# A change to a kernel

A Trainium2 kernel in raw Bass. Each change is traced through the code before it is run; then its result is given, and at the end why.

## The inputs

The reference program's inputs, by name, type and shape:

~~~text
x: float32 [8, 256, 256]
ctx_2048: float32 [8, 77, 512]
mask_BxS2_ik0: int32 [8, 77]
mask_BxS2_if0: int32 [8, 77]
L0_xattn_b: float32 [1]
L0_ffn_gate_w: float32 [256, 8]
L0_ffn_Wg: float32 [8, 256, 704]
L0_ffn_Wu: float32 [8, 256, 704]
L0_ffn_Wd: float32 [8, 704, 256]
L0_ffn_Sg: float32 [256, 352]
L0_ffn_Su: float32 [256, 352]
L0_ffn_Sd: float32 [352, 256]
L1_xattn_W_in: float32 [256, 256]
L1_xattn_b_in: float32 [256]
L1_xattn_g_res: float32 [256]
L1_xattn_g_init: float32 [512]
L1_ffn_gate_w: float32 [32, 256]
L1_ffn_e_bias: float32 [32]
L1_ffn_up_w: float32 [32, 128, 256]
L1_ffn_down_w: float32 [32, 256, 128]
L1_ffn_shared_up_w: float32 [512, 256]
L1_ffn_shared_down_w: float32 [256, 512]
~~~

## The kernel

This version passes the check below. Parts that the changes do not touch are left out, as marked.

~~~python
from contextlib import ExitStack
import numpy as np
# ... lines 3 to 9 stand in the diff
ALU = mybir.AluOpType
ACT = mybir.ActivationFunctionType
AX = mybir.AxisListType
P = 128
B, S, D = 8, 256, 256
NT = B * S // P
NG = NT // 4
KV = 77
NH, DH = 8, 32
E0, I0, IS0 = 8, 704, 352
E1 = 32
# ... lines 21 to 33 stand in the diff
CL = CI + P
CT = CL + 77
CT2 = CT + 77
# ... lines 37 to 47 stand in the diff
    eps = np.float32(0.001)
    dt = -np.log(-np.expm1(-eps), dtype=np.float32)
    a = np.exp(-dt, dtype=np.float32)
    b = np.exp(-eps, dtype=np.float32)
    j = np.arange(KV)
    gap = j[None, :] - j[:, None]
    low = np.where(gap >= 0, np.float64(a) ** np.maximum(gap, 0), 0.0) * np.float64(b)
    c[:KV, CL:CL + KV] = np.where(low < 1e-37, 0.0, low)
    c[:KV, CT:CT + KV] = gap >= 0
    t = np.arange(S)
    for k in range(2):
        c[:, CT2 + k * S:CT2 + (k + 1) * S] = (np.arange(P)[:, None] + k * P) <= t[None, :]
# ... lines 60 to 71 stand in the diff
        self.sem, self.count, self.items, self.met = sem, 0, [], {}
    def __call__(self, fn, *after, sig=True):
        for w in after:
            if w is None:
                continue
            sem, value = w
            if self.met.get(sem.name, 0) < value:
                self.met[sem.name] = value
                self.items.append((None, sem, value))
        self.items.append((fn, self.sem if sig else None, 1))
        if sig:
            self.count += 1
        return (self.sem, self.count)
    def wait(self, w):
        sem, value = w
        if self.met.get(sem.name, 0) < value:
            self.met[sem.name] = value
            self.items.append((None, sem, value))
    def dma(self, fn, sem, value, *after):
        self(fn, *after, sig=False)
        self.items[-1] = (fn, sem, 16)
        return (sem, value)
    def issue(self, eng):
        for fn, sem, value in self.items:
            if fn is None:
                eng.wait_ge(sem, value)
            else:
                ins = fn(eng)
                if sem is not None:
                    ins.then_inc(sem, value)
def build(nc, x, ctxt, mask, plT, b0, gate0, w0, w0s, winT, b_in, g_res, g_init, gate1, e_bias, w1, consts, out):
    xd = x.rearrange("b (s p) d -> p (b s) d", p=P)
    od = out.rearrange("b (s p) d -> p (b s) d", p=P)
# ... lines 105 to 110 stand in the diff
        def sb(name, shape, dt=F32):
            return alloc(st, name, shape, dt)
        def sem(name):
            return st.enter_context(nc.semaphore(name))
        pe, act, dve, pool, sp = (Queue(sem("s_" + n)) for n in ("pe", "act", "dve", "pool", "sp"))
        X = sb("X", [P, NT, D])
        CC = sb("CC", [P, NC_])
        IDB = sb("IDB", [P, P], BF16)
        TRB = sb("TRB", [P, P], BF16)
        ONB = sb("ONB", [P, P], BF16)
        EB = sb("EB", [P, 32])
# ... lines 122 to 129 stand in the diff
        VE = sb("VE", [P, NT])
        RS = sb("RS", [P, NT])
        RT = sb("RT", [P, NT])
        RI = sb("RI", [P, NT], I32)
        RI2 = sb("RI2", [P, NT], I32)
# ... lines 135 to 139 left out
        PR = sb("PR", [P, 4, NT])
        SLOT = sb("SLOT", [P, 2, NT], U32)
        TAB = sb("TAB", [1, NBLK], I32)
        PB = st.enter_context(nc.psum_tensor("PB", [P, 8, 512], F32))
# ... lines 144 to 150 stand in the diff
        s_ga = [sem(f"s_ga{i}") for i in range(4)]
        ident = CC[:, CI:CI + P]
        one = ExitStack()
        WS = sb("WS", [P, WSH])
        WK = sb("WK", [P, 5152])
# ... lines 156 to 169 left out
        XNA = BIG[:, 4, 0:NT * D].rearrange("p (t d) -> p t d", t=NT)
# ... lines 171 to 173 left out
        def load(name, k, dst, src, q=sp, *after):
            return q.dma(lambda e: e.dma_start(dst, src), s_in[name], 16 * k, *after)
        t_x = [sp.dma(lambda e: e.dma_start(X[:, 0:4, :], xd[:, 0:4, :]), s_x[0], 16)] + [None] * (NG - 1)
        t_cc = load("cc", 1, CC[:], consts)
# ... lines 178 to 189 left out
        t_sm = (s_in["sm"], 64)
# ... lines 191 to 199 left out
        def rsqrt_steps(v, y, *after):
            n, m = v.shape[-1], v.shape[0]
            ri, ri2, rt = RI[0:m, 0:n], RI2[0:m, 0:n], RT[0:m, 0:n]
# ... lines 203 to 216 left out
        t_idb = dve(lambda e: e.tensor_copy(IDB[:], ident), t_cc)
        t_trb = dve(lambda e: e.tensor_copy(TRB[:], CC[:, CTR:CTR + P]), t_cc)
        t_onb = pool(lambda e: e.memset(ONB[:], 1.0))
# ... lines 220 to 248 left out
        def first_norm(g):
            for i in range(4 * g, 4 * g + 4):
                dve(lambda e, i=i: e.bn_stats(BNS[:, i % 4, :], X[:, i, :]), t_x[g], *bn[-4:])
            for i in range(4 * g, 4 * g + 4):
                t = dve(lambda e, i=i: e.bn_aggr(MV[:, i, :], BNS[:, i % 4, :]), (dve.sem, dve.count - 3))
# ... lines 254 to 292 left out
            F["sel"] = dve(lambda e: e.tensor_scalar(s, s, float(KV - 1), CC[0:KV, CJ:CJ + 1],
                                                     ALU.min, ALU.is_equal), F["b7"])
# ... lines 295 to 369 left out
            g["mx"] = dve(lambda e: e.tensor_reduce(M8[:], s, AX.X, ALU.max), g["s1"], tk(i - 1, "s2"))
# ... lines 371 to 473 left out
        def bc(ap, n):
            return ap.unsqueeze(len(ap.shape)).broadcast_to([*ap.shape, n])
        def iota(n, m=NT):
            return CC[:, CIO:CIO + n].unsqueeze(1).broadcast_to([P, m, n])
        LG0 = WK[:, 0:128].rearrange("p (t e) -> p t e", t=NT)
        m8 = WK[:, 128:256].rearrange("p (t e) -> p t e", t=NT)
        i8 = WK[:, 256:384].bitcast(U32).rearrange("p (t e) -> p t e", t=NT)
        if_ = WK[:, 384:512].rearrange("p (t e) -> p t e", t=NT)
# ... lines 482 to 493 left out
        def routing():
# ... lines 495 to 506 left out
            t_mm = dve(lambda e: e.tensor_tensor(MM, A1, A2, ALU.add), t1, t2)
# ... lines 508 to 546 left out
            Z["pr"] = dve(lambda e: e.tensor_tensor(PR[:, 1, :], PR[:, 3, :], PR[:, 0, :], ALU.mult), t)
        t_sc = [(s_sc[q], 16 * 8) for q in range(NG)]
        XS = WK[:, 1536:1536 + 768].rearrange("p (a d) -> p a d", a=3)
        SGB = WK[:, 2304:2304 + 704]
        HB = WK[:, 3008:3008 + 1536].rearrange("p (a c) -> p a c", a=2)
        XLATE = WK[:, 4544:5056].rearrange("p (a d) -> p a d", a=2)
# ... lines 553 to 558 left out
        R = [dict() for _ in items]
# ... lines 560 to 607 left out
        def turn_h(n):
            kind, i = items[n]
# ... lines 610 to 621 left out
        def down(n):
            kind, i = items[n]
            if kind == "b":
                def wsl(a, b):
                    return BIG[:, bass.ds(regs[i], 1), a:b].rearrange("p e c -> p (e c)")
                base, nch = 4 * I0, 6
            else:
                def wsl(a, b):
                    return WS[:, a:b]
                base, nch = 4 * IS0, 3
# ... lines 632 to 644 left out
        s_y2 = [sem(f"s_y{i}") for i in range(2)]
# ... lines 646 to 673 left out
                down(n - 1)
            next(steps0, None)
# ... lines 676 to 720 stand in the diff
            return (1, 3)[i % 2] if i < 4 else 2 + i % 2
        def gather(i):
            for k in range(2):
                t = pool.dma(lambda e, k=k: e.indirect_dma_start(
                    out=GY[:, i % 4, k, :], out_offset=None, in_=DY,
# ... lines 726 to 738 stand in the diff
        def combine(g):
            a, b = 4 * g, 4 * g + 4
            for i in range(a, b):
# ... lines 742 to 749 stand in the diff
                if i + 4 < NT:
                    gather(i + 4)
                yield int(i % 2 == 1)
            H3[("cs", g)] = t
        def attend(g):
            a, b = 4 * g, 4 * g + 4
            t = dve(lambda e: e.tensor_scalar(VE[:, a:b], MV[:, a:b, 1], 1.0 + EPS, EPS * EPS, ALU.mult, ALU.add),
                    H3[("cs", g)])
# ... lines 758 to 768 stand in the diff
            def mul(i):
                o, k = PB[:, bank(i), D:2 * D], bank(i)
                for c in range(2):
                    pe(lambda e, c=c: e.matmul(o, XP(i)[:, c, :], WIN[:, c, :], start=(c == 0), stop=False),
                       H3[("x", i)], H3["win"], *BK[k])
# ... lines 774 to 789 left out
        def prep(g):
            a, b = 4 * g, 4 * g + 4
            t = dve(lambda e: e.tensor_scalar(VE[:, a:b], MV[:, a:b, 1], EPS, None, ALU.add), H3["s"])
# ... lines 793 to 818 stand in the diff
            turn(a)
# ... lines 820 to 826 left out
            yield 1
# ... lines 828 to 836 stand in the diff
                return dve(fn, *after)
# ... lines 838 to 912 stand in the diff
                for x in list(live):
                    if next(x, 1):
# ... lines 915 to 922 stand in the diff
            for g in range(NG):
                yield from attend(g)
                yield from prep(g)
                done.add(("s", g))
# ... lines 927 to 934 left out
        def until(what, *gens):
            while what not in done:
                slot(*gens)
        after_steps, route_steps = prepare(), routes()
        for n in range(LB + 2, N + 1):
            k = n - LB - 2
            block_iteration(n)
            if k < 2:
# ... lines 943 to 951 stand in the diff
        last1 = (R[N - 1]["dn"], R[N - 1]["y"])
        for q_ in (act, dve, pool):
            for t in last1:
# ... lines 955 to 1047 stand in the diff
                pe.issue(e)
            @block.vector
            def _(e):
                dve.issue(e)
            @block.scalar
            def _(e):
                act.issue(e)
            @block.gpsimd
            def _(e):
                pool.issue(e)
            @block.sync
            def _(e):
                sp.issue(e)
                e.wait_ge(s_out, 16 * NG)
def rows(a):
    return np.moveaxis(a.reshape(*a.shape[:-2], 2, P, a.shape[-1]), -3, -2).reshape(*a.shape[:-2], P, -1)
def weights_l0(i):
# ... lines 1065 to 1068 left out
    s = np.concatenate([s, np.zeros((3 * P - IS0, D), np.float32)], 0).reshape(3, P, D).transpose(1, 0, 2)
    ws = [rows(np.asarray(i["L0_ffn_Sg"])), rows(np.asarray(i["L0_ffn_Su"])), s.reshape(P, -1)]
    return np.concatenate(w, 2), np.concatenate(ws, 1)
def chunks_l1(i):
# ... lines 1073 to 1080 stand in the diff
    from concourse.bass_utils import run_bass_kernel_spmd as _run
    i = {k: np.asarray(v) for k, v in inputs.items()}
    def split_rows(a):
        return np.ascontiguousarray(a.reshape(2, P, -1).transpose(1, 0, 2))
# ... lines 1085 to 1103 left out
~~~

## The check

Each version is built for the chip and then run in the instruction-level simulator with its race detector on. The run must end, and the outputs must be finite and agree with the reference within bounds. A version can fail by a data race, a semaphore race, a deadlock, NaN or inf, wrong values, a read of memory that it has not written, or a refusal by the build. The simulator fills memory that was never written with NaN and refuses most reads of bytes that still belong to an earlier tile.

## Change 1, to the kernel above

~~~diff
--- before.py
+++ after.py
@@ -3,7 +3,6 @@
 import concourse.bass as bass
 from concourse import mybir
 F32 = mybir.dt.float32
-F32R = mybir.dt.float32r
 BF16 = mybir.dt.bfloat16
 I32 = mybir.dt.int32
 U32 = mybir.dt.uint32
@@ -21,13 +20,16 @@
 NBLK = NT * 2 + E0 - 1
 WE = 4 * I0 + 6 * D
 WSH = 4 * IS0 + 3 * D
-C1 = 36
 SC = 4
-FIRST = 3 * SC
-RING = 4 * SC
+TOPK = 6
+CAP = B * S + P
+RW = 300
+RK, RC, RT6 = D, D + 8, D + 40
+NB1 = (B * S * TOPK + E1 * (P - 1)) // P
+DEAD = E1 * CAP + 1
+LOW = -3.0e38
 EARLY = 12
 LATE = NT - EARLY
-LAG = 2
 EPS = 1e-5
 RSQ_MAGIC = 1597463007.0
 CI = 0
@@ -37,11 +39,12 @@
 CIO = CT2 + 512
 CTC = CIO + NBLK
 CJ = CTC + 2
-CS1 = CJ + 1
-CTR = CS1 + 32
+CTR = CJ + 1
 CIM = CTR + P
 CLO = CIM + 16
-NC_ = CLO + 64
+CT6 = CLO + 64
+CB = CT6 + NT
+NC_ = CB + 32
 def shape_constants():
     c = np.zeros((P, NC_), np.float32)
     c[:, CI:CI + P] = np.eye(P, dtype=np.float32)
@@ -60,12 +63,12 @@
         c[:, CTC + k] = np.arange(P) + k * P
     c[:, CIO:CIO + NBLK] = np.arange(NBLK)
     c[:, CJ] = np.arange(P)
-    for part in range(3):
-        c[part * 32:part * 32 + 32, CS1:CS1 + 32] = np.eye(32)
     c[:, CTR:CTR + P] = np.arange(P)[:, None] < np.arange(P)[None, :]
     c[:, CIM:CIM + 16] = np.arange(16) * P
     e = np.arange(8)
     c[:, CLO:CLO + 64] = (e[None, :] < e[:, None]).reshape(-1)
+    c[:, CT6:CT6 + NT] = (np.arange(NT)[None, :] * P + np.arange(P)[:, None]) * TOPK + P
+    c[:, CB:CB + E1] = np.arange(E1) * CAP + 1
     return c
 class Queue:
     def __init__(self, sem):
@@ -105,6 +108,8 @@
     DX = nc.dram_tensor("sorted_x", (NBLK * P, D), F32).ap()
     DY = nc.dram_tensor("sorted_y", (NBLK * P, D), F32).ap()
     DS = nc.dram_tensor("patches", (2, KV + 1, B * D), F32).ap()
+    DX1 = nc.dram_tensor("rows_in", (DEAD + P, RW), F32).ap()
+    DY1 = nc.dram_tensor("rows_out", (P + B * S * TOPK, D), F32).ap()
     with ExitStack() as st:
         def alloc(st, name, shape, dt=F32):
             return st.enter_context(nc.sbuf_tensor(name, shape, dt))
@@ -122,8 +127,6 @@
         B0 = sb("B0", [P, 1])
         G0 = sb("G0", [P, 2, 8])
         G1 = sb("G1", [P, 2, 32])
-        G1H = sb("G1H", [P, 2, 32], F32R)
-        G1L = sb("G1L", [P, 2, 32], F32R)
         GR = sb("GR", [P, 2])
         BNS = sb("BNS", [P, 4, 6])
         MV = sb("MV", [P, NT, 2])
@@ -144,7 +147,12 @@
         s_x = [sem(f"s_x{i}") for i in range(NG)]
         s_in = {n: sem("s_in_" + n) for n in ("cc", "b0", "ctx0", "ctx1", "mask", "pl", "sm", "gi", "bin", "win", "ws", "w5", "w4", "dp")}
         s_w = [sem(f"s_w{i}") for i in range(4)]
-        s_st = [sem(f"s_st{i}") for i in range(2)]
+        s_w1 = [sem(f"s_w1{i}") for i in range(5)]
+        s_row = [sem(f"s_row{i}") for i in range(NG)]
+        s_pad = sem("s_pad")
+        s_xb = [sem(f"s_xb{i}") for i in range(12)]
+        s_yb = [sem(f"s_yb{i}") for i in range(8)]
+        s_y6 = [sem(f"s_y6{i}") for i in range(10)]
         s_xs = [sem(f"s_xs{i}") for i in range(3)]
         s_zero, s_spill, s_out = (sem(n) for n in ("s_zero", "s_spill", "s_out"))
         s_sc = [sem(f"s_sc{i}") for i in range(NG)]
@@ -676,45 +684,53 @@
         t_f0 = R[LB]["dn"]
         t_ys = [R[LB]["ys"], R[LB - 1]["ys"]]
         one.close()
-        XH = sb("XH", [P, 2, NT * P], F32R)
-        XL = sb("XL", [P, 2, NT * P], F32R)
-        WH = sb("WH", [P, RING, 512], F32R)
-        WL = sb("WL", [P, RING, 512], F32R)
-        ST = sb("ST", [P, 2, 512])
-        HH = sb("HH", [P, 3, 512], F32R)
-        HL = sb("HL", [P, 3, 512], F32R)
-        DP = sb("DP", [KV + 1, B, D])
-        SELT = sb("SELT", [KV + 1, NT * P])
+        W1E = sb("W1E", [P, E1, 512])
+        W1S = sb("W1S", [P, SC, 512])
+        XTA = sb("XTA", [P, 2, NT * P])
+        XR = sb("XR", [P, NT, RW])
+        R16 = sb("R16", [P, 4096])
         WIN = sb("WIN", [P, 2, D])
         XQ = sb("XQ", [P, 4, D])
         GY = sb("GY", [P, 4, 2, D])
-        XF = sb("XF", [P, 2, 2, P])
         XTW = sb("XTW", [P, 2, 2, P])
+        SC_ = sb("SC_", [P, 2, 4, 32])
+        XTB = sb("XTB", [P, 3, 2, 2, P])
+        MB1 = sb("MB1", [P, 1552])
         for q_ in (act, dve, pool, sp):
             q_.wait(t_f0)
-        SG, HQ, HF = (WK[:, 1024 * k:1024 * k + 1024].rearrange("p (a c) -> p a c", a=2) for k in range(3))
-        CT_ = WK[0:96, 3072:4096].bitcast(BF16)
-        SCW = WK[:, 4096:5120]
-        SEL = WS[0:96, 0:E1 * P // 2].bitcast(BF16)
-        SC_ = sb("SC_", [P, 2, 4, 32])
-        load("dp", 1, DP[:].rearrange("k b d -> k (b d)"), DS[0], sp)
-        load("dp", 2, SELT[:], DS[1], sp)
+        DP = R16[0:KV + 1, 0:B * D].rearrange("k (b d) -> k b d", b=B)
+        SELT = R16[0:KV + 1, 2048:4096]
+        XB = R16[:, 0:12 * RW].rearrange("p (a c) -> p a c", a=12)
+        SG, HF = (WK[:, 1024 * k:1024 * k + 1024].rearrange("p (a c) -> p a c", a=2) for k in range(2))
+        ZT = WK[:, 2048:2048 + RW]
+        HT1 = WK[:, 2348:3116].rearrange("p (a b c) -> p a b c", a=3, b=2)
+        SG1 = WK[:, 3116:3628].rearrange("p (a c) -> p a c", a=2)
+        H1 = WK[:, 3628:4140].rearrange("p (a c) -> p a c", a=2)
+        D2 = WK[:, 3628:3628 + 256].rearrange("p (a c) -> p a c", a=2)
+        SCW = WK[:, 4140:5152]
+        YB = WS[:, 0:2048].rearrange("p (a d) -> p a d", a=8)
+        POS, EBK, WT = (MB1[:, k * P:(k + 1) * P] for k in range(3))
+        DST = MB1[:, 384:512].bitcast(U32)
+        OH = MB1[:, 512:768].rearrange("p (a t e) -> p a t e", a=2, t=4)
+        K8 = MB1[:, 768:832].rearrange("p (a t e) -> p a t e", a=2, t=4)
+        KK = MB1[:, 832:840].rearrange("p (a t) -> p a t", a=2)
+        SLOT1 = MB1[:, 840:968].bitcast(U32).rearrange("p (t k) -> p t k", t=NT)
+        TABR = MB1[0:1, 968:1096].bitcast(I32)
+        TABE = MB1[0:1, 1096:1224].bitcast(I32)
+        TABP = MB1[0:1, 1224:1256].bitcast(I32)
+        ONF = MB1[:, 1256:1384]
+        BASE = MB1[:, 1384:1416]
+        SCAN = MB1[:, 1416:1512].rearrange("p (a c) -> p a c", a=2)
+        NB_1 = MB1[:, 1512:1544]
+        EV = MB1[:, 1544:1552]
+        load("dp", 1, R16[0:KV + 1, 0:2048], DS[0], sp)
+        load("dp", 2, SELT, DS[1], sp)
         t_dp = (s_in["dp"], 32)
         t_win = load("win", 1, WIN[:], winT, sp)
-        t = dve(lambda e: e.tensor_copy(G1H[:], G1[:]), t_sm)
-        t_gates = dve(lambda e: e.tensor_tensor(G1L[:], G1[:], G1H[:].bitcast(F32), ALU.subtract), t)
-        staged, ready, split_done = {}, {}, {}
-        def stage(c):
-            staged[c] = sp.dma(lambda e: e.dma_start(ST[:, c % 2, :], w1[c]), s_st[c % 2], 16 * (c // 2 + 1),
-                               *split_done.get(c - 2, ()))
-        def split(c, *after):
-            th = act(lambda e: e.activation(WH[:, c % RING, :], ST[:, c % 2, :], ACT.Copy), staged[c], *after)
-            tl = pool(lambda e: e.tensor_tensor(WL[:, c % RING, :], ST[:, c % 2, :], WH[:, c % RING, :].bitcast(F32),
-                                                ALU.subtract), th, *after)
-            split_done[c] = (th, tl)
-            ready[c] = tl
-            if c + 2 < C1:
-                stage(c + 2)
+        t_w1s = sp.dma(lambda e: e.dma_start(W1S[:], w1[0:SC].rearrange("c p n -> p c n")), s_w1[4], 16)
+        t_w1e = [sp.dma(lambda e, q=q: e.dma_start(
+            W1E[:, 8 * q:8 * q + 8, :], w1[SC + 8 * q:SC + 8 * q + 8].rearrange("c p n -> p c n")), s_w1[q], 16)
+            for q in range(4)]
         H3 = {}
         BK = {1: (R[LB]["sg"],), 3: (R[LB]["h"],)}
         def bank(i):
@@ -726,13 +742,13 @@
                     in_offset=bass.IndirectOffsetOnAxis(ap=SLOT[:, k, i:i + 1], axis=0)), s_ga[i % 4],
                     16 * (2 * (i // 4) + k + 1), *t_ys, H3.get(("g", i - 4)))
             H3[("y", i)] = t
-        def scaled(i, t):
-            H3[("q", i)] = dve(lambda e: e.tensor_scalar(XQ[:, i % 4, :], X[:, i, :], MV[:, i, 0:1], RS[:, i:i + 1],
+        def scaled(i, t, dst):
+            H3[("q", i)] = dve(lambda e: e.tensor_scalar(dst, X[:, i, :], MV[:, i, 0:1], RS[:, i:i + 1],
                                                          ALU.subtract, ALU.mult), t, H3.get(("tq", i % 4)))
-        def turned(i):
+        def turned(i, src):
             b = bank(i)
             for c in range(2):
-                t = pe(lambda e, c=c: e.transpose(PB[:, b, c * P:(c + 1) * P], XQ[:, i % 4, c * P:(c + 1) * P], ident),
+                t = pe(lambda e, c=c: e.transpose(PB[:, b, c * P:(c + 1) * P], src[:, c * P:(c + 1) * P], ident),
                        H3[("q", i)], *BK.get(b, ()))
             H3[("tq", i % 4)] = t
             return b, t
@@ -742,8 +758,7 @@
                 t = H3[("y", i)]
                 for k in range(2):
                     t = dve(lambda e, i=i, k=k: e.scalar_tensor_tensor(
-                        X[:, i, :], GY[:, i % 4, k, :], PR[:, k, i:i + 1], X[:, i, :], ALU.mult, ALU.add), t,
-                        H3.get("late"))
+                        X[:, i, :], GY[:, i % 4, k, :], PR[:, k, i:i + 1], X[:, i, :], ALU.mult, ALU.add), t)
                     yield 0
                 H3[("g", i)] = t
                 t = stats(i, t)
@@ -758,11 +773,11 @@
             t = yield from rsqrt_steps(VE[:, a:b], RS[:, a:b], t)
             yield 1
             for i in range(a, b):
-                scaled(i, t)
+                scaled(i, t, XQ[:, i % 4, :])
                 yield 0
             yield 1
             def turn(i):
-                k, t = turned(i)
+                k, t = turned(i, XQ[:, i % 4, :])
                 H3[("x", i)] = act(lambda e: e.activation(XP(i).rearrange("p c t -> p (c t)"), PB[:, k, 0:D], ACT.Copy),
                                    t, H3.get(("m", i - 4)))
                 BK[k] = (H3[("x", i)],)
@@ -793,26 +808,19 @@
             t = yield from rsqrt_steps(VE[:, a:b], RS[:, a:b], t)
             yield 1
             for i in range(a, b):
-                scaled(i, t)
+                scaled(i, t, XR[:, i, 0:D])
                 yield 0
             yield 1
             def turn(i):
-                k, t = turned(i)
-                ps = PB[:, k, 0:D].rearrange("p (c t) -> p c t", c=2)
-                tf = act(lambda e: e.activation(XF[:, i % 2, :, :], ps, ACT.Copy), t, H3.get(("lo", i - 2)))
-                th = act(lambda e: e.activation(XH[:, :, i * P:(i + 1) * P], ps, ACT.Copy), t)
-                BK[k] = (tf, th)
-                H3[("lo", i)] = pool(lambda e: e.tensor_tensor(XL[:, :, i * P:(i + 1) * P], XF[:, i % 2, :, :],
-                                                               XH[:, :, i * P:(i + 1) * P].bitcast(F32),
-                                                               ALU.subtract), th)
+                k, t = turned(i, XR[:, i, 0:D])
+                H3[("xt", i)] = act(lambda e: e.activation(XTA[:, :, i * P:(i + 1) * P],
+                                                           PB[:, k, 0:D].rearrange("p (c t) -> p c t", c=2), ACT.Copy), t)
+                BK[k] = (H3[("xt", i)],)
             def rout(i):
-                n, k = 0, bank(i)
+                k = bank(i)
                 for c in range(2):
-                    for x_, w in ((XH, G1H), (XH, G1L), (XL, G1H)):
-                        t = pe(lambda e, x_=x_, w=w, c=c, n=n: e.matmul(
-                            PB[:, k, 256:288], x_[:, c, i * P:(i + 1) * P], w[:, c, :],
-                            start=(n == 0), stop=(n == 5)), H3[("lo", i)], t_gates, *BK[k])
-                        n += 1
+                    t = pe(lambda e, c=c: e.matmul(PB[:, k, 256:288], XTA[:, c, i * P:(i + 1) * P], G1[:, c, :],
+                                                   start=(c == 0), stop=(c == 1)), H3[("xt", i)], t_sm, *BK[k])
                 H3[("r", g)] = act(lambda e: e.activation(SC_[:, g % 2, i % 4, :], PB[:, k, 256:288], ACT.Sigmoid), t,
                                    H3.get(("comb", g - 2)))
                 BK[k] = (H3[("r", g)],)
@@ -828,9 +836,32 @@
             rout(a + 2)
             rout(a + 3)
             yield 1
+        at_ = [0]
+        def room(n, w):
+            a = at_[0]
+            at_[0] += n * w
+            return SCW[:, a:a + n * w].rearrange("p (t e) -> p t e", t=n)
+        scb, rep = room(4, 40), room(4, 40)
+        mx, sm2 = room(4, 16), room(4, 16)
+        gs, gr = room(4, 12), room(4, 12)
+        ga, gb = room(4, 8), room(4, 8)
+        m8r = room(4, 8)
+        smb = room(4, 16).rearrange("p t e -> p (t e)").bitcast(BF16).rearrange("p (t e) -> p t e", t=4)
+        cmb, tt = room(4, 32), room(4, 32)
+        den = room(1, 4).rearrange("p a t -> p (a t)")
+        def route_init():
+            for v in (scb[:, :, 32:40], gs[:, :, 8:12]):
+                t = dve(lambda e, v=v: e.memset(v, LOW))
+            t = dve(lambda e: e.memset(SCAN, 0.0))
+            t = dve(lambda e: e.tensor_copy(BASE, CC[:, CB:CB + E1]), t_cc)
+            t = dve(lambda e: e.memset(XR[:, :, RT6:RW], 0.0))
+            t = dve(lambda e: e.tensor_copy(XR[:, :, RT6], CC[:, CT6:CT6 + NT]), t)
+            H3["ri"] = t
+            t = pool(lambda e: e.memset(ZT, 0.0))
+            H3["ones"] = pool(lambda e: e.memset(ONF, 1.0))
+            sp.dma(lambda e: e.dma_start(DX1[DEAD:DEAD + P, :], ZT), s_pad, 16, t)
         def route(g):
-            def room(at, n):
-                return SCW[:, at:at + n].rearrange("p (t e) -> p t e", t=4)
+            a, b = 4 * g, 4 * g + 4
             count = [0]
             def op(fn, *after):
                 count[0] += 1
@@ -838,75 +869,75 @@
             def pace():
                 return int(count[0] % 5 == 0)
             scr = SC_[:, g % 2, :, :]
-            scb, tmp = room(0, 128), room(128, 128)
-            s4 = SCW[:, 0:128].rearrange("p (g f) -> p g f", f=4)
-            w = [SCW[:, 256 + 32 * k:288 + 32 * k] for k in range(7)]
-            m8, i8, if_ = room(480, 32), SCW[:, 512:544].bitcast(U32).rearrange("p (t e) -> p t e", t=4), room(544, 32)
-            C3 = SCW[:, 576:768].bitcast(BF16).rearrange("p (t a e) -> p t a e", t=4, a=3)
-            den = SCW[:, 768:772]
-            sm = room(784, 128)
-            t = op(lambda e: e.tensor_tensor(scb, scr, EB[:].unsqueeze(1).broadcast_to([P, 4, 32]), ALU.add),
-                   H3[("r", g)], t_sm, H3.get(("c3", g - 1)))
+            s32 = scb[:, :, 0:32]
+            pair = s32.rearrange("p t (q w) -> p t q w", w=2)
+            s4 = s32.rearrange("p t (q f) -> p t q f", f=4)
+            mxp = mx.rearrange("p t (q w) -> p t q w", w=2)
+            smp = sm2.rearrange("p t (q w) -> p t q w", w=2)
+            t = op(lambda e: e.tensor_tensor(s32, scr, EB[:].unsqueeze(1).broadcast_to([P, 4, 32]), ALU.add),
+                   H3[("r", g)], t_sm, H3["ri"])
             yield 0
-            for o, a, b_, f in ((w[0], s4[:, :, 0], s4[:, :, 1], ALU.max), (w[1], s4[:, :, 0], s4[:, :, 1], ALU.min),
-                                (w[2], s4[:, :, 2], s4[:, :, 3], ALU.max), (w[3], s4[:, :, 2], s4[:, :, 3], ALU.min),
-                                (w[4], w[0], w[2], ALU.add), (w[5], w[0], w[1], ALU.add), (w[6], w[2], w[3], ALU.add),
-                                (w[5], w[5], w[6], ALU.max), (w[4], w[4], w[5], ALU.max)):
-                t = op(lambda e, o=o, a=a, b_=b_, f=f: e.tensor_tensor(o, a, b_, f), t)
+            t1 = op(lambda e: e.tensor_tensor(mx, pair[:, :, :, 0], pair[:, :, :, 1], ALU.max), t)
+            t2 = op(lambda e: e.tensor_tensor(sm2, pair[:, :, :, 0], pair[:, :, :, 1], ALU.add), t)
+            yield 0
+            t1 = op(lambda e: e.tensor_tensor(ga, mxp[:, :, :, 0], mxp[:, :, :, 1], ALU.add), t1)
+            t2 = op(lambda e: e.tensor_tensor(gb, smp[:, :, :, 0], smp[:, :, :, 1], ALU.max), t2)
+            yield 0
+            t = op(lambda e: e.tensor_tensor(gs[:, :, 0:8], ga, gb, ALU.max), t1, t2)
+            yield pace()
+            def top(src, dst, k, t):
+                for i in range(4):
+                    t1 = op(lambda e, i=i: e.max(m8r[:, i, :], src[:, i, :]), t)
                 yield pace()
-            gs = w[4].rearrange("p (t e) -> p t e", t=4)
-            def top(src, t):
+                t1 = op(lambda e: e.memset(m8r[:, :, k:8], LOW), t1)
+                yield 0
                 for i in range(4):
-                    t1 = op(lambda e, i=i: e.max(m8[:, i, :], src[:, i, :]), t)
+                    t = op(lambda e, i=i: e.match_replace(dst[:, i, :], m8r[:, i, :], src[:, i, :], LOW), t1)
                 yield pace()
-                for i in range(4):
-                    t = op(lambda e, i=i: e.max_index(i8[:, i, :], m8[:, i, :], src[:, i, :]), t1)
-                yield pace()
-                return op(lambda e: e.tensor_copy(if_, i8), t)
-            def chosen(dst, tmp, n, k, t):
-                t = op(lambda e: e.tensor_tensor(dst, iota(n, 4), bc(if_[:, :, 0], n), ALU.is_equal), t)
-                for j in range(1, k):
-                    t = op(lambda e, j=j: e.tensor_tensor(tmp, iota(n, 4), bc(if_[:, :, j], n), ALU.is_equal), t)
-                    yield pace()
-                    t = op(lambda e: e.tensor_tensor(dst, dst, tmp, ALU.add), t)
-                    yield pace()
                 return t
-            t = yield from top(gs, t)
-            t = yield from chosen(w[0].rearrange("p (t e) -> p t e", t=4), w[1].rearrange("p (t e) -> p t e", t=4), 8, 4, t)
-            t = op(lambda e: e.tensor_tensor(s4, s4, bc(w[0], 4), ALU.mult), t)
+            t = yield from top(gs, gr, 4, t)
+            t = op(lambda e: e.tensor_tensor(ga, gs[:, :, 0:8], gr[:, :, 0:8], ALU.is_gt), t)
+            yield 0
+            t = op(lambda e: e.tensor_tensor(s4, s4, bc(ga, 4), ALU.mult), t)
             yield pace()
-            t = yield from top(scb, t)
-            t = yield from chosen(sm, tmp, 32, 6, t)
-            t = op(lambda e: e.tensor_tensor(scb, sm, scr, ALU.mult), t)
+            t = yield from top(scb, rep, TOPK, t)
+            t = op(lambda e: e.tensor_tensor(smb, s32, rep[:, :, 0:32], ALU.is_gt), t)
+            H3[("sm", g)] = t
+            pe(lambda e: e.matmul(PB[:, 5, 0:128], TRB[:], smb.rearrange("p t e -> p (t e)"), start=True, stop=False,
+                                  skip_group_check=True), t, t_trb, t_onb, H3.get("base"))
+            for i in range(4):
+                t_rk = pe(lambda e, i=i: e.matmul(PB[:, 5, (i + 1) * 32:160], ONB[:],
+                                                  smb[:, i, :].unsqueeze(1).broadcast_to([P, 4 - i, 32]), start=False,
+                                                  stop=(i == 3), skip_group_check=True))
+            yield pace()
+            t = op(lambda e: e.tensor_tensor(cmb, smb, scr, ALU.mult), t)
             H3[("comb", g)] = t
-            yield pace()
-            t = op(lambda e: e.tensor_reduce(den, scb, AX.X, ALU.add), t)
-            yield pace()
+            yield 0
+            t = op(lambda e: e.tensor_reduce(den, cmb, AX.X, ALU.add), t)
+            yield 0
             t = op(lambda e: e.tensor_scalar(den, den, 1e-20, None, ALU.add), t)
             yield pace()
             t = op(lambda e: e.reciprocal(den, den), t)
+            yield 0
+            t_cb = op(lambda e: e.scalar_tensor_tensor(XR[:, a:b, RC:RC + 32], cmb, 2.5, bc(den, 32), ALU.mult,
+                                                       ALU.mult), t)
             yield pace()
-            t = op(lambda e: e.tensor_scalar(den, den, 2.5, None, ALU.mult), t)
-            yield pace()
-            t = op(lambda e: e.tensor_tensor(scb, scb, bc(den, 32), ALU.mult), t)
-            yield pace()
-            t = op(lambda e: e.tensor_copy(C3[:, :, 0, :], scb), t)
-            t = op(lambda e: e.tensor_tensor(tmp, scb, C3[:, :, 0, :], ALU.subtract), t)
-            yield pace()
-            t = op(lambda e: e.tensor_copy(C3[:, :, 1, :], tmp), t)
-            t = op(lambda e: e.tensor_tensor(tmp, tmp, C3[:, :, 1, :], ALU.subtract), t)
-            yield pace()
-            t = op(lambda e: e.tensor_copy(C3[:, :, 2, :], tmp), t)
+            t = op(lambda e: e.tensor_tensor(tt, PB[:, 5, 0:128].rearrange("p (t e) -> p t e", t=4),
+                                             BASE.unsqueeze(1).broadcast_to([P, 4, 32]), ALU.add), t_rk, H3.get("base"))
+            H3["base"] = op(lambda e: e.tensor_tensor(BASE, BASE, PB[:, 5, 128:160], ALU.add), t)
+            yield 0
+            t = op(lambda e: e.tensor_tensor(tt, tt, smb, ALU.mult), t)
+            yield 0
+            for i in range(a, b):
+                t1 = op(lambda e, i=i: e.max(XR[:, i, RK:RK + 8], tt[:, i - a, :]), t)
+            yield 0
+            t = op(lambda e: e.tensor_copy(SLOT1[:, a:b, :], XR[:, a:b, RK:RK + 8]), t1)
+            for i in range(a, b):
+                for j in range(TOPK):
+                    pool.dma(lambda e, i=i, j=j: e.indirect_dma_start(
+                        out=DX1, out_offset=bass.IndirectOffsetOnAxis(ap=SLOT1[:, i, j:j + 1], axis=0),
+                        in_=XR[:, i, :], in_offset=None), s_row[g], 16 * (6 * (i - a) + j + 1), t, t_cb)
             yield 1
-            for i in range(4 * g, 4 * g + 4):
-                k = 2 + i % 2
-                pb = PB[0:96, k, 384:448].bitcast(BF16)
-                t2 = pe(lambda e, i=i, pb=pb: e.transpose(pb, C3[:, i % 4, :, :].rearrange("p a e -> p (a e)"),
-                                                          IDB[:]), t, t_idb, *BK.get(k, ()))
-                t3 = act(lambda e, i=i, pb=pb: e.activation(CT_[:, i * P:(i + 1) * P], pb, ACT.Copy), t2)
-                BK[k] = (t3,)
-            H3[("c3", g)] = t2
-            H3[("ct", g)] = t3
         def slot(*gens):
             live = [x for x in gens if x is not None]
             while live:
@@ -915,8 +946,6 @@
                         live.remove(x)
         for i in range(4):
             gather(i)
-        stage(0)
-        stage(1)
         done = set()
         def prepare():
             yield from combine(0)
@@ -943,9 +972,6 @@
                 H3["win"] = dve(lambda e, k=k: e.tensor_scalar(WIN[:, k, :], WIN[:, k, :], GR[:, k:k + 1], None,
                                                                ALU.mult), t_win, t_sm)
             slot(after_steps)
-            splits = range(k * 2 * SC // LATE, min(2 * SC, (k + 1) * 2 * SC // LATE))
-            for c in splits:
-                split(c)
             down(n - 1)
             slot(after_steps)
         until(("s", 0), after_steps)
@@ -955,93 +981,189 @@
                 q_.wait(t)
         for t in (R[N - 1]["sg"], R[N - 1]["h"], R[N - 1]["hta"], R[N - 1]["xt"], R[N - 1]["y"], *BK[1], *BK[3]):
             pe.wait(t)
-        shared, routed = list(range(SC)), list(range(SC, FIRST))
-        segments = [(0, k, g, shared if k == "s" else routed)
-                    for k, g in (("s", 0), ("s", 1), ("e", 0), ("s", 2), ("e", 1), ("s", 3), ("e", 2), ("e", 3))]
-        for c0 in range(FIRST, C1, SC):
-            segments += [(1 + (c0 - FIRST) // SC, "e", g, list(range(c0, c0 + SC))) for g in range(NG)]
-        order = [(s0, k, g, c, c == cs[0], c == cs[-1]) for s0, k, g, cs in segments for c in cs]
-        N1 = len(order)
-        rec = [dict() for _ in order]
-        drained, chunk_done, ends = [None], {}, {}
+        route_init()
+        units = [(c, g) for g in range(NG) for c in range(SC)]
+        rec = [dict() for _ in units]
+        drained = [None] * NG
         def up1(n):
-            s0, kind, g, c, first, last = order[n]
-            r_, b, q = c % RING, n % 2, rec[n]
-            o = rec[n - 2] if n >= 2 else {}
-            cols = slice(g * 512, g * 512 + 512)
-            i = 0
+            c, g = units[n]
+            b, q, o = n % 2, rec[n], rec[n - 2] if n >= 2 else {}
             for k in range(2):
-                wc = slice(k * P, (k + 1) * P)
-                for w, a in ((WH, XH), (WH, XL), (WL, XH)):
-                    q["up"] = pe(lambda e, w=w, a=a, k=k, wc=wc, i=i: e.matmul(
-                        PB[:, b, :], w[:, r_, wc], a[:, k, cols], start=(i == 0), stop=(i == 5)),
-                        ready[c], H3[("lo", 4 * g + 3)], o.get("sg"))
-                    i += 1
-            if c >= SC:
-                q["bc"] = pe(lambda e: e.matmul(PB[:, 4 + b, :], SEL[:, (c - SC) * P:(c - SC + 1) * P],
-                                                CT_[:, cols], start=True, stop=True), H3["sel"], H3[("ct", g)], o.get("q"))
-        def mid1(n):
-            s0, kind, g, c, first, last = order[n]
+                q["up"] = pe(lambda e, k=k: e.matmul(PB[:, b, :], W1S[:, c, k * P:(k + 1) * P],
+                                                     XTA[:, k, g * 512:g * 512 + 512], start=(k == 0), stop=(k == 1)),
+                             t_w1s, H3[("xt", 4 * g + 3)], o.get("sg"))
+            q["sg"] = act(lambda e: e.activation(SG[:, b, :], PB[:, b, :], ACT.Relu), q["up"], o.get("h"))
+            q["h"] = act(lambda e: e.activation(HF[:, b, :], SG[:, b, :], ACT.Square), q["sg"], o.get("dn"))
+        def down1(n):
+            c, g = units[n]
             b, q = n % 2, rec[n]
-            o = rec[n - 2] if n >= 2 else {}
-            q["sg"] = act(lambda e: e.activation(SG[:, b, :], PB[:, b, :], ACT.Relu),
-                          q["up"], o.get("q"), o.get("h"))
-            if c >= SC:
-                q["q"] = dve(lambda e: e.tensor_tensor(HQ[:, b, :], SG[:, b, :], PB[:, 4 + b, :], ALU.mult),
-                             q["sg"], q["bc"])
-                q["h"] = dve(lambda e: e.tensor_tensor(HF[:, b, :], HQ[:, b, :], SG[:, b, :], ALU.mult),
-                             q["q"], o.get("hh"), o.get("hl"))
-            else:
-                q["h"] = dve(lambda e: e.tensor_tensor(HF[:, b, :], SG[:, b, :], SG[:, b, :], ALU.mult),
-                             q["sg"], o.get("hh"), o.get("hl"))
-        def halve1(n):
-            b, r3, q = n % 2, n % 3, rec[n]
-            o3 = rec[n - 3] if n >= 3 else {}
-            q["hh"] = act(lambda e: e.activation(HH[:, r3, :], HF[:, b, :], ACT.Copy), q["h"], o3.get("dn"))
-            q["hl"] = pool(lambda e: e.tensor_tensor(HL[:, r3, :], HF[:, b, :], HH[:, r3, :].bitcast(F32),
-                                                     ALU.subtract), q["hh"])
-        def down1(n):
-            s0, kind, g, c, first, last = order[n]
-            r3, q, r_ = n % 3, rec[n], c % RING
             for t4 in range(4):
-                for i, (h, w) in enumerate(((HH, WH), (HH, WL), (HL, WH))):
-                    q["dn"] = pe(lambda e, h=h, w=w, i=i, t4=t4: e.matmul(
-                        PB[:, 6 + t4 // 2, (t4 % 2) * D:(t4 % 2 + 1) * D],
-                        h[:, r3, t4 * P:(t4 + 1) * P], w[:, r_, 256:512],
-                        start=(first and i == 0 and t4 % 2 == 0), stop=(last and i == 2),
-                        skip_group_check=True), q["hl"], drained[0] if first else None)
-            chunk_done[c] = q["dn"]
-            if last:
+                q["dn"] = pe(lambda e, t4=t4: e.matmul(
+                    PB[:, 6 + t4 // 2, (t4 % 2) * D:(t4 % 2 + 1) * D],
+                    HF[:, b, t4 * P:(t4 + 1) * P], W1S[:, c, 256:512],
+                    start=(c == 0 and t4 % 2 == 0), stop=(c == SC - 1), skip_group_check=True),
+                    q["h"], drained[g - 1] if g and c == 0 else None)
+            if c == SC - 1:
                 xs = X[:, 4 * g:4 * g + 4, :]
-                drained[0] = ends[g] = dve(lambda e: e.tensor_tensor(
+                drained[g] = dve(lambda e: e.tensor_tensor(
                     xs, PB[:, 6:8, :].rearrange("p a (t d) -> p (a t) d", t=2), xs, ALU.add), q["dn"])
-        todo = list(range(2 * SC, C1))
-        for n in range(N1 + LAG):
-            if n < N1:
-                s0, kind, g, c, first, last = order[n]
-                cc = todo[0] if todo else C1
-                if (cc < FIRST or (cc < min(C1, FIRST + SC * (s0 + 1)) and n % 4 == 1)):
-                    todo.pop(0)
-                    split(cc, chunk_done.get(cc - RING))
-                if s0 == 0 and first:
-                    until((kind, g), after_steps, route_steps)
+        for n in range(len(units) + 1):
+            if n < len(units):
+                if n % SC == 0:
+                    until(("s", units[n][1]), after_steps, route_steps)
                 up1(n)
-                mid1(n)
-                if n < 4:
-                    H3["sel"] = dve(lambda e, a=8 * n: e.tensor_copy(
-                        SEL[:, a * P:(a + 8) * P].rearrange("k (e c) -> k e c", c=P),
-                        bc(CC[0:96, CS1 + a:CS1 + a + 8], P)), t_cc)
-                if s0 == 0:
-                    slot(after_steps)
-            if 1 <= n < N1 + 1:
-                halve1(n - 1)
-            if n >= LAG:
-                down1(n - LAG)
-            if n < N1 and s0 == 0:
-                slot(route_steps, after_steps if n < SC else None)
-        for g in range(NG):
-            sp.dma(lambda e, g=g: e.dma_start(od[:, 4 * g:4 * g + 4, :], X[:, 4 * g:4 * g + 4, :]), s_out,
-                   16 * (g + 1), ends[g])
+                slot(after_steps, route_steps)
+            if n >= 1:
+                down1(n - 1)
+                slot(route_steps)
+        until(("e", NG - 1), route_steps)
+        t = dve(lambda e: e.tensor_copy(TABP, BASE[0:1, :]), H3["base"])
+        for x_ in range(E1):
+            sp(lambda e, x_=x_: pad.__setitem__(x_, e.value_load(TABP[0:1, x_:x_ + 1], min_val=0, max_val=DEAD)),
+               t, sig=False)
+            t_pad = sp.dma(lambda e, x_=x_: e.dma_start(DX1[bass.ds(pad[x_], P), :], ZT), s_pad, 16 * (x_ + 2))
+        pad = {}
+        cmpv = cmb.rearrange("p t e -> p (t e)")
+        over = tt
+        wide = WK[:, 3116:3628].rearrange("p (e m) -> p e m", e=E1)
+        t = dve(lambda e: e.tensor_tensor(NB_1, BASE, CC[:, CB:CB + E1], ALU.subtract), H3["base"])
+        t = dve(lambda e: e.tensor_tensor(wide, bc(NB_1, 16), CC[:, CIM:CIM + 16].unsqueeze(1).broadcast_to([P, E1, 16]),
+                                          ALU.is_gt), t)
+        t = dve(lambda e: e.tensor_reduce(NB_1, wide, AX.X, ALU.add), t)
+        t = dve(lambda e: e.tensor_copy(SCAN[:, 0, 16:48], NB_1), t)
+        for k in range(5):
+            s_, d_ = k % 2, (k + 1) % 2
+            t = dve(lambda e, s_=s_, d_=d_, k=k: e.tensor_tensor(
+                SCAN[:, d_, 16:48], SCAN[:, s_, 16:48], SCAN[:, s_, 16 - (1 << k):48 - (1 << k)], ALU.add), t)
+        le = cmpv[:, 0:32]
+        t_le = dve(lambda e: e.tensor_scalar(le, SCAN[:, 1, 16:48], CC[:, CJ:CJ + 1], None, ALU.is_le), t)
+        t1 = dve(lambda e: e.tensor_reduce(EV[:, 0:1], le, AX.X, ALU.add), t_le)
+        t = dve(lambda e: e.tensor_tensor(cmpv[:, 32:64], le, NB_1, ALU.mult), t_le)
+        t = dve(lambda e: e.tensor_reduce(EV[:, 1:2], cmpv[:, 32:64], AX.X, ALU.add), t)
+        t = dve(lambda e: e.tensor_tensor(EV[:, 2:3], CC[:, CJ:CJ + 1], EV[:, 1:2], ALU.subtract), t)
+        t = dve(lambda e: e.tensor_scalar(EV[:, 2:3], EV[:, 2:3], float(P), 1.0, ALU.mult, ALU.add), t)
+        t = dve(lambda e: e.scalar_tensor_tensor(EV[:, 2:3], EV[:, 0:1], float(CAP), EV[:, 2:3], ALU.mult, ALU.add),
+                t, t1)
+        t = dve(lambda e: e.tensor_scalar(EV[:, 2:3], EV[:, 2:3], float(DEAD), None, ALU.min), t)
+        t1 = dve(lambda e: e.tensor_scalar(EV[:, 0:1], EV[:, 0:1], float(E1 - 1), None, ALU.min), t)
+        t = dve(lambda e: e.tensor_scalar(D2[:, 0, :], ident, EV[:, 2:3], None, ALU.mult), t)
+        t = dve(lambda e: e.tensor_scalar(D2[:, 1, :], ident, EV[:, 0:1], None, ALU.mult), t1)
+        t = pe(lambda e: e.matmul(PB[:, 4, 0:256], ONF, D2.rearrange("p a c -> p (a c)"), start=True, stop=True), t,
+               H3["ones"])
+        t_tab = dve(lambda e: e.tensor_copy(TABR, PB[0:1, 4, 0:128]), t)
+        t_tabe = dve(lambda e: e.tensor_copy(TABE, PB[0:1, 4, 128:256]), t)
+        dve(lambda e: e.tensor_scalar(POS, PB[:, 4, 0:128], CC[:, CJ:CJ + 1], None, ALU.add), t)
+        t_meta = dve(lambda e: e.tensor_copy(EBK, PB[:, 4, 128:256]), t)
+        NPR = P // 2
+        G = [dict() for _ in range(NPR)]
+        MQ, XL_, YT = {}, {}, {}
+        row_of, exp_of = {}, {}
+        def pr(s, what):
+            return G[s].get(what) if 0 <= s < NPR else None
+        def fetch1(s):
+            for b in (2 * s, 2 * s + 1):
+                sp(lambda e, b=b: row_of.__setitem__(b, e.value_load(TABR[0:1, b:b + 1], min_val=0, max_val=DEAD)),
+                   t_tab, sig=False)
+                XL_[b] = sp.dma(lambda e, b=b: e.dma_start(XB[:, b % 12, :], DX1[bass.ds(row_of[b], P), :]),
+                                s_xb[b % 12], 16 * (b // 12 + 1), t_pad, H3[("m", NT - 1)],
+                                *[(s_row[g], 16 * 24) for g in range(NG)], pr(s - 6, "T"), MQ.get((s - 6) // 2))
+        def turn1(s):
+            for j in range(2):
+                for k in range(2):
+                    G[s]["T"] = pe(lambda e, j=j, k=k: e.transpose(
+                        PB[:, s % 2, (2 * j + k) * P:(2 * j + k + 1) * P], XB[:, (2 * s + j) % 12, k * P:(k + 1) * P],
+                        ident), XL_[2 * s + j], pr(s - 2, "xt"), rec[-2 + s % 2]["sg"])
+            G[s]["xt"] = act(lambda e: e.activation(XTB[:, s % 3, :, :, :].rearrange("p a k t -> p (a k t)"),
+                                                    PB[:, s % 2, :], ACT.Copy), G[s]["T"], pr(s - 3, "U"))
+        def meta1(q):
+            a, m = 4 * q, q % 2
+            xb = XB[:, a % 12:a % 12 + 4, :]
+            ready = [XL_[b] for b in range(a, a + 4)]
+            t = dve(lambda e: e.tensor_tensor(K8[:, m, :, :], xb[:, :, RK:RK + 8], bc(POS[:, a:a + 4], 8), ALU.is_gt),
+                    t_meta, *ready)
+            t2 = dve(lambda e: e.tensor_tensor(OH[:, m, :, :], iota(32, 4), bc(EBK[:, a:a + 4], 32), ALU.is_equal))
+            t = dve(lambda e: e.tensor_reduce(KK[:, m, :], K8[:, m, :, :], AX.X, ALU.add), t)
+            t2 = dve(lambda e: e.tensor_tensor(OH[:, m, :, :], OH[:, m, :, :], xb[:, :, RC:RC + 32], ALU.mult), t2)
+            t = dve(lambda e: e.scalar_tensor_tensor(DST[:, a:a + 4], xb[:, :, RT6], CC[:, CJ:CJ + 1], KK[:, m, :],
+                                                     ALU.max, ALU.add), t)
+            MQ[q] = dve(lambda e: e.tensor_reduce(WT[:, a:a + 4], OH[:, m, :, :], AX.X, ALU.add), t2)
+        def w1e(b, lo, hi):
+            return W1E[:, bass.ds(exp_of[b], 1), lo:hi].rearrange("p e c -> p (e c)")
+        def up2(s):
+            for j in range(2):
+                b = 2 * s + j
+                pe(lambda e, b=b: exp_of.__setitem__(b, e.value_load(TABE[0:1, b:b + 1], min_val=0, max_val=E1 - 1)),
+                   t_tabe, *(t_w1e if s == 0 else ()), sig=False)
+                for k in range(2):
+                    G[s]["U"] = pe(lambda e, b=b, j=j, k=k: e.matmul(
+                        PB[:, 4 + s % 2, j * P:(j + 1) * P], XTB[:, s % 3, j, k, :], w1e(b, k * P, (k + 1) * P),
+                        start=(k == 0), stop=(k == 1)), G[s]["xt"], pr(s - 2, "sg"), H3["base"], t_meta)
+            G[s]["sg"] = act(lambda e: e.activation(SG1[:, s % 2, :], PB[:, 4 + s % 2, 0:256], ACT.Relu), G[s]["U"],
+                             pr(s - 2, "h"), t_meta)
+        def mid2(s):
+            for j in range(2):
+                b = 2 * s + j
+                G[s]["h"] = dve(lambda e, b=b, j=j: e.scalar_tensor_tensor(
+                    H1[:, s % 2, j * P:(j + 1) * P], SG1[:, s % 2, j * P:(j + 1) * P], WT[:, b:b + 1],
+                    SG1[:, s % 2, j * P:(j + 1) * P], ALU.mult, ALU.mult), G[s]["sg"], pr(s - 2, "HT"), MQ[s // 2])
+        def turnh(s):
+            for j in range(2):
+                G[s]["HT"] = pe(lambda e, j=j: e.transpose(PB[:, 6 + s % 2, j * P:(j + 1) * P],
+                                                           H1[:, s % 2, j * P:(j + 1) * P], ident),
+                                G[s]["h"], pr(s - 2, "ht"), drained[NG - 1])
+            G[s]["ht"] = dve(lambda e: e.tensor_copy(HT1[:, s % 3, :, :].rearrange("p b c -> p (b c)"),
+                                                     PB[:, 6 + s % 2, 0:256]), G[s]["HT"], pr(s - 3, "D"))
+        def down2(s):
+            for j in range(2):
+                b = 2 * s + j
+                G[s]["D"] = pe(lambda e, b=b, j=j: e.matmul(PB[:, 2 + s % 2, j * D:(j + 1) * D], HT1[:, s % 3, j, :],
+                                                            w1e(b, 256, 512), start=True, stop=True),
+                               G[s]["ht"], pr(s - 2, "y"), *BK[2], *BK[3])
+            b = 2 * s
+            G[s]["y"] = act(lambda e, b=b: e.activation(YB[:, b % 8:b % 8 + 2, :].rearrange("p a d -> p (a d)"),
+                                                   PB[:, 2 + s % 2, :], ACT.Copy), G[s]["D"], YT.get(b - 8),
+                            YT.get(b - 7))
+            for b in (2 * s, 2 * s + 1):
+                YT[b] = pool.dma(lambda e, b=b: e.indirect_dma_start(
+                    out=DY1, out_offset=bass.IndirectOffsetOnAxis(ap=DST[:, b:b + 1], axis=0),
+                    in_=YB[:, b % 8, :], in_offset=None), s_yb[b % 8], 16 * (b // 8 + 1), G[s]["y"], MQ[s // 2])
+        for s in range(6):
+            fetch1(s)
+        for s in range(-1, NPR + 3):
+            if 0 <= s - 3:
+                down2(s - 3)
+            if s + 1 < NPR:
+                turn1(s + 1)
+                if (s + 1) % 2 == 0:
+                    meta1((s + 1) // 2)
+                if s + 7 < NPR:
+                    fetch1(s + 7)
+            if 0 <= s < NPR:
+                up2(s)
+            if 0 <= s - 1 < NPR:
+                mid2(s - 1)
+                turnh(s - 1)
+        Y6 = W1E[:].rearrange("p e c -> p (e c)")[:, 0:10 * TOPK * D].rearrange("p (a c) -> p a c", a=10)
+        y6d = DY1[P:P + B * S * TOPK, :].rearrange("(t p k) d -> t p (k d)", p=P, k=TOPK)
+        SUM = H1[:].rearrange("p a (b c) -> p (a b) c", b=1)
+        sums, adds = {}, {}
+        def fetch6(i):
+            sums[("l", i)] = sp.dma(lambda e: e.dma_start(Y6[:, i % 10, :], y6d[i]), s_y6[i % 10], 16 * (i // 10 + 1),
+                                    G[NPR - 1]["D"], sums.get(i - 10), *[YT[P - 8 + k] for k in range(8)])
+        for i in range(NT):
+            if i < 10:
+                fetch6(i)
+        for i in range(NT):
+            sums[i] = dve(lambda e, i=i: e.tensor_reduce(
+                SUM[:, i % 2, :], Y6[:, i % 10, :].rearrange("p (k d) -> p d k", k=TOPK), AX.X, ALU.add),
+                sums[("l", i)], adds.get(i - 2), G[NPR - 1]["HT"])
+            adds[i] = dve(lambda e, i=i: e.tensor_tensor(X[:, i, :], X[:, i, :], SUM[:, i % 2, :], ALU.add), sums[i])
+            if i + 10 < NT:
+                fetch6(i + 10)
+            if i % 4 == 3:
+                g = i // 4
+                sp.dma(lambda e, g=g: e.dma_start(od[:, 4 * g:4 * g + 4, :], X[:, 4 * g:4 * g + 4, :]), s_out,
+                       16 * (g + 1), adds[i])
         with nc.Block() as block:
             @block.tensor
             def _(e):
@@ -1073,8 +1195,8 @@
     u = np.concatenate([np.asarray(i["L1_ffn_shared_up_w"]), np.asarray(i["L1_ffn_up_w"]).reshape(E1 * P, D)], 0)
     d = np.concatenate([np.asarray(i["L1_ffn_shared_down_w"]).T,
                         np.asarray(i["L1_ffn_down_w"]).transpose(0, 2, 1).reshape(E1 * P, D)], 0)
-    u = u.T.reshape(2, P, C1, P).transpose(2, 1, 0, 3).reshape(C1, P, 2 * P)
-    return np.ascontiguousarray(np.concatenate([u, d.reshape(C1, P, D)], 2))
+    u = u.T.reshape(2, P, SC + E1, P).transpose(2, 1, 0, 3).reshape(SC + E1, P, 2 * P)
+    return np.ascontiguousarray(np.concatenate([u, d.reshape(SC + E1, P, D)], 2))
 def kernel(**inputs):
     import concourse.bacc as _bacc
     from concourse import mybir as _mybir
~~~

### Trace

1. The diff, hunk by hunk.
- Header and constants: F32R, C1, RING and LAG go. TOPK=6, CAP=2176, RW=300, RK=256, RC=264, RT6=296 and DEAD=32*2176+1=69633 come in. Table columns CT6 and CB replace CS1.
- DRAM DX1 (69761 x 300) and DY1 (12416 x 256) are added.
- G1H/G1L are dropped. Semaphores s_w1, s_row, s_pad, s_xb, s_yb and s_y6 replace s_st.
- SBUF after `one.close()`: W1E, W1S, XTA, XR, R16, XTB and MB1 replace the halved buffers. WK and WS get new views.
- `scaled`/`turned` take the buffer as an argument, and H3 "late" goes. `prep` routes in fp32.
- `route` becomes max plus match_replace, with ranks in PSUM bank 5 and 24 scatters per group.
- The dense expert loop becomes a shared loop (banks 0, 1, 6, 7), a table build (bank 4), 64 block pairs (banks 0 to 7) and a final sum of six rows per token.
- `chunks_l1` uses SC+E1=36, the value of the old C1.

2. Space. The new late buffers are 65536+8192+16384+19200+16384+2048+4096+8192+2048+1024+6144+6208 = 155456 bytes. The old ones were 150528. The growth is about 4.8 KiB, less 512 bytes for G1H/G1L. Adding X 16384, CC 1092*4=4368, WS 8704, WK 20608 and roughly 2.4 KB of printed small buffers gives about 207.9 KB, against 208 KiB = 212992 that the Trainium skill's SBUF page calls usable. Some allocations stand in omitted lines, so this stays a small open risk.

3. Views. MB1: POS, EBK, WT and DST fill 0:512, OH 2*4*32 ends at 768, K8 at 832, KK at 840, SLOT1 at 968, TABR at 1096, TABE at 1224, TABP at 1256, ONF at 1384, BASE at 1416, SCAN at 1512, NB_1 at 1544, EV at 1552. No overlap. The rooms in SCW sum to 160+160+64+64+48+48+32+32+32+64+128+128+4 = 964 of 1012. YB needs 2048 of WS's 2176. Y6 needs 15360 of 16384.

4. Does XB overwrite DP and SELT while they are read? XB is R16[:, 0:3600]. `fetch1` waits `H3[("m", NT - 1)]`. The body of `mul` is mostly left out; this token also guards XP reuse, which fits it being the last matmul of a tile.

5. Top-k. `gs[:, :, 8:12]` holds four LOW values and m8r gets LOW in 4:8, so those four match only the tail. For k=6, two LOW values match among eight in scb[32:40]. `is_gt` against the replaced copy then marks exactly the chosen entries. The pair formula, max(max01+max23, max(sum01, sum23)), is the top-two sum, as before. `H3["ri"]` orders the LOW fills first, and `route_init()` runs before any route step.

6. Ranks. The TRB matmul has start=True on bank 5 columns 0:128. Matmul i then covers (i+1)*32:160 with 4-i copies: i=0 writes 128 columns, i=3 writes 32. The PSUM page states that `first_mm` clears the whole bank's bits, so columns 128:160 are overwritten first and then accumulate. Tile i receives the counts of earlier tiles, and 128:160 the group total. DVE waits `t_rk`; the next group's matmul waits `H3.get("base")`, so the bank is not shared in time. smb is rewritten only after DVE has passed `t_rk`. The 3-D moving operand into a 2-D output has equal element counts.

7. SC_ has two slots, and its writer waits `H3.get(("comb", g - 2))`. Could prep(2) be emitted before route(0)? The old `until(("e", 0))` before `s2` is gone. A route group has truthy yields after ops 10, 15, 30 and the end: four slots. Each unit iteration gives route two slots and preparation one, and `attend` plus `prep` show at least six truthy yields per group before the omitted ones. route(0) therefore ends within about two or three iterations, before prep(2) reaches `rout`. `routes` itself is left out.

8. Positions. BASE starts at e*2176+1, so positions are positive and unselected entries are zero. The scatter sends six rows. The 24 DMAs per group meet `(s_row[g], 16 * 24)`, the full total. Pads start at e*CAP+1+count and run 128 rows, ending by e*CAP+2176, below the next region; the last stays below DEAD. s_pad counts 1+32=33 DMAs, and the final value is 16*33. `pad = {}` stands after the lambdas but before `issue`, and the closure finds it.

9. Block table. `wide` sums ceil(count/128). The scan goes 0→1→0→1→0→1 and ends in SCAN[:,1]; k=4 reads 0:32 with zeros in 0:16. EV2 = e*CAP+1+128*(block-start), clipped at DEAD; at most 127 live blocks fit in 128. ONF times the diagonal broadcasts it. Every row fetched is a token, a pad or the DEAD zeros, all 300 columns written.

10. Destinations. max(RT6, p)+KK gives 128+6*token+k for a real row and p for a zero row. The view y6d starts at row 128 with k innermost: consistent. Each of the 12288 rows is written once.

11. Do scatters collide? Zero rows of different blocks go to DY1 rows 0..127, and up to eight scatters are in flight, ordered only by ring slot. These are unordered writes to the same DRAM bytes, all zeros, and nothing reads them. Results are unaffected. If the detector resolves indirect addresses, this is a possible race; the printed lines do not settle that.

12. Rings. fetch1(6) at s=-1 waits T of pair 0 and MQ[0], both just emitted; a middle one, fetch1(37) at s=30, waits T(31) and MQ[15], emitted at s=29. The same two waits guard s_xb reuse. XTB waits U(s-3), HT1 waits D(s-3), H1 waits HT(s-2), YB waits the scatters of b-8 and b-7. The last, down2(63), is at s=66.

13. Banks. Bank 4 waits `t_meta`, bank 5 `H3["base"]`, banks 6 and 7 `drained[NG - 1]`, banks 2 and 3 `*BK[2], *BK[3]`, banks 0 and 1 `rec[-2 + s % 2]["sg"]`, units 14 and 15, matching parity. Each pair's two groups in a bank are finished one after the other. D2 under H1 is read by PE before `t_tab`, which DVE passes first.

14. Shared loop deadlock? up1(n) needs sg(n-2); h(n) needs dn(n-2), emitted at iteration n-1. down1 at c==0 waits the previous drain. No cycle. In `down2`, ht(n) waits D(n-3), emitted one iteration earlier.

15. Final sum. `fetch6` waits G[63]["D"] before overwriting W1E and the last eight scatters, whose counts cover each s_yb. SUM waits adds(i-2). Ten Y6 slots are refilled after sums.get(i-10).

16. Weighing: no certain fault was found. The riskiest new access is the fetch from DX1, closed by `t_pad` and `[(s_row[g], 16 * 24) ...]`. The remaining doubts are the dump rows of step 11 and the space of step 2. The forecast is a pass.

Verdict before the run: it passes the check (chance of passing: 70 in 100).

### Result

The version failed with a data race.

~~~text
RaceCondition: Single-core race (core 0)
WRITE(rows_out) without proper synchronization with prior op WRITE(rows_out) that updates s_yb3 to 32, but this WRITE only waited on s_yb3 >= 16. Both are SDMA packets (numbered per (queue, engine) ring, over the whole run, in the order their producers registered them): prior is packet #171 on SWDGE queue 0 (qPoolDynamic) engine 7; current is packet #174 on SWDGE queue 0 (qPoolDynamic) engine 7: same ring (engine 7), but no packet from #171 up to (not including) #174 carries DMB or WB, and a bit on the later packet itself orders nothing before it. Remedy: DMB or WB on the earlier packet (or on [cut]
Prior Instruction I-15062 :  PL DMACopy out=[dt.float32@rows_out_set:[[256, 12416], [1, 256]]] in=[dt.float32@WS_set+768:[[2176, 128], [1, 256]], dt.uint32@MB1_set+395:[[1552, 128], [1, 1]], R[Pool_last_index_15060]] queue=qPoolDynamic mode=Copy oob_is_err=True cce_op=AluOpType.bypass single_packet=False ant_dge_precooked=False  update:S[s_yb3]+=16
Current Instruction I-15074 :  PL DMACopy out=[dt.float32@rows_out_set:[[256, 12416], [1, 256]]] in=[dt.float32@WS_set+1536:[[2176, 128], [1, 256]], dt.uint32@MB1_set+398:[[1552, 128], [1, 1]], R[Pool_last_index_15072]] queue=qPoolDynamic mode=Copy oob_is_err=True cce_op=AluOpType.bypass single_packet=False ant_dge_precooked=False  update:S[s_yb6]+=16
~~~

## Trying a fix

Step 11 found it. The prior write is block 11 (`MB1_set+395`, `s_yb3` to 32), the current one block 14 (`MB1_set+398`, `s_yb6`), both into the dump rows of `rows_out`. Only `s_yb3 >= 16`, block 3, was waited for. Blocks in flight need separate dump rows.

~~~diff
--- before.py
+++ after.py
@@ -28,4 +28,5 @@
 NB1 = (B * S * TOPK + E1 * (P - 1)) // P
 DEAD = E1 * CAP + 1
+DUMP = 8 * P
 LOW = -3.0e38
 EARLY = 12
@@ -68,5 +69,5 @@
     e = np.arange(8)
     c[:, CLO:CLO + 64] = (e[None, :] < e[:, None]).reshape(-1)
-    c[:, CT6:CT6 + NT] = (np.arange(NT)[None, :] * P + np.arange(P)[:, None]) * TOPK + P
+    c[:, CT6:CT6 + NT] = (np.arange(NT)[None, :] * P + np.arange(P)[:, None]) * TOPK + DUMP
     c[:, CB:CB + E1] = np.arange(E1) * CAP + 1
     return c
@@ -110,5 +111,5 @@
     DS = nc.dram_tensor("patches", (2, KV + 1, B * D), F32).ap()
     DX1 = nc.dram_tensor("rows_in", (DEAD + P, RW), F32).ap()
-    DY1 = nc.dram_tensor("rows_out", (P + B * S * TOPK, D), F32).ap()
+    DY1 = nc.dram_tensor("rows_out", (DUMP + B * S * TOPK, D), F32).ap()
     with ExitStack() as st:
         def alloc(st, name, shape, dt=F32):
@@ -1085,6 +1086,7 @@
             t = dve(lambda e: e.tensor_reduce(KK[:, m, :], K8[:, m, :, :], AX.X, ALU.add), t)
             t2 = dve(lambda e: e.tensor_tensor(OH[:, m, :, :], OH[:, m, :, :], xb[:, :, RC:RC + 32], ALU.mult), t2)
-            t = dve(lambda e: e.scalar_tensor_tensor(DST[:, a:a + 4], xb[:, :, RT6], CC[:, CJ:CJ + 1], KK[:, m, :],
-                                                     ALU.max, ALU.add), t)
+            t = dve(lambda e: e.tensor_tensor(KK[:, m, :], xb[:, :, RT6], KK[:, m, :], ALU.add), t)
+            t = dve(lambda e: e.scalar_tensor_tensor(DST[:, a:a + 4], CC[:, CIM + a % 8:CIM + a % 8 + 4],
+                                                     CC[:, CJ:CJ + 1], KK[:, m, :], ALU.add, ALU.max), t)
             MQ[q] = dve(lambda e: e.tensor_reduce(WT[:, a:a + 4], OH[:, m, :, :], AX.X, ALU.add), t2)
         def w1e(b, lo, hi):
@@ -1145,5 +1147,5 @@
                 turnh(s - 1)
         Y6 = W1E[:].rearrange("p e c -> p (e c)")[:, 0:10 * TOPK * D].rearrange("p (a c) -> p a c", a=10)
-        y6d = DY1[P:P + B * S * TOPK, :].rearrange("(t p k) d -> t p (k d)", p=P, k=TOPK)
+        y6d = DY1[DUMP:DUMP + B * S * TOPK, :].rearrange("(t p k) d -> t p (k d)", p=P, k=TOPK)
         SUM = H1[:].rearrange("p a (b c) -> p (a b) c", b=1)
         sums, adds = {}, {}
~~~

A zero row of block b now goes to 128*(b%8)+p, at most 1023; real rows start at 1024. Blocks eight apart share rows, but the later scatter waits for `G[s]["y"]`, which waited for `YT` of b-8. `KK` is updated in place behind a wait, and no SBUF is added. What remains is a fault in the final sum or in omitted lines that this race hid, or a wrong value, since the run stopped before the outputs. Chance of passing: 80 in 100.

The patched version passed the check.

The run confirms the patch as a whole under the race detector; the patched version was not run on a chip. It cures the fault: blocks with equal `b % 8` share rows but are ordered through `YT`. No overlap is given up; `rows_out` grows by 896 rows, and `meta1` gains one vector step. The rotation holds only while each scatter waits for the one eight blocks before it; with more than eight `YB` slots it would need more dump rows. "Only `s_yb3 >= 16`, block 3, was waited for" is false beyond that semaphore: `YT.get(6)` and `YT.get(7)` were awaited too.

## Why change 1 failed

Two writes to one row need a wait between them, even inside one ring, where a later write is not ordered after an earlier one; the Trainium skill's DMA page gives that rule. Before the change no scatter wrote the expert outputs of this layer: the dense loop summed them in PSUM and added them to `X`, so it had no padding rows to place. By the code a chip would not be harmed by this pair: every colliding row is zero and `y6d` starts at row 128.

The trace in hindsight. Step 11 went wrong in its weight, not its facts. It closed with "Results are unaffected" and left the race as merely possible, although the check lists a data race as a failure of its own, whatever the values. The printed index is plainly max(0, p) for a zero row, and the waits on earlier scatters reach back seven or eight blocks, so nearer ones stay unordered. Step 16 should have made this the forecast.

Step 12 has a slip: at s=30 `turn1(31)` emits T(31) in that same iteration, not at s=29; only MQ[15] is from s=29. The order still holds, since `turn1` precedes `fetch1`. Step 14 places the wait of ht(n) in `down2`; it stands in `turnh`, and the order it states holds. The space doubt of step 2 did not materialise, as the build went through and the patched version, which adds no SBUF, passed.

To carry over. When padded blocks are scattered through an index table, work out the destination of the padding rows for two blocks in flight: a dump row that two scatters share with no wait between them is an unordered write that this check refuses, even if every writer stores zero and nothing reads it.
